# A change to a kernel

A Trainium2 kernel in Tile for eight cores. Each change is traced through the code before it is run; then its result is given, and at the end why.

## The inputs

From the reference program:

~~~python
kernel_name = 'mk_recurrent_d1_jaxref_r4_0cc78c'
_drawn_inputs = setup_float32
def setup_float32(seed: int=0):
    np.random.seed(seed)
    _w = jnp.asarray
    def _L0_attn_setup():
        import jax, jax.numpy as jnp
        import numpy as np
        B, S, D = (2, 512, 1024)
        NH, NKV = (32, 8)
        HD = D // NH
        NREP = NH // NKV
        SCALE = HD ** (-0.5)
        key = jax.random.key(0)
        kx, kq, kk, kv, ko = jax.random.split(key, 5)
        s = 0.02
        return {'x': jax.random.normal(kx, (B, S, D), dtype=jnp.float32), 'wq': jax.random.normal(kq, (D, NH * HD), dtype=jnp.float32) * s, 'wk': jax.random.normal(kk, (D, NKV * HD), dtype=jnp.float32) * s, 'wv': jax.random.normal(kv, (D, NKV * HD), dtype=jnp.float32) * s, 'wo': jax.random.normal(ko, (NH * HD, D), dtype=jnp.float32) * s}
    _L0_attn_in = _L0_attn_setup()
    def _L0_ffn_setup():
        import jax, jax.numpy as jnp
        import numpy as np
        B, S, D, O, E, R = (2, 1024, 1024, 1024, 8, 16)
        TOP_K = 2
        SCALING = 32.0 / 16.0
        key = jax.random.key(0)
        k = jax.random.split(key, 6)
        x = jax.random.normal(k[0], (B, S, D), dtype=jnp.float32)
        W_base = jax.random.normal(k[1], (O, D), dtype=jnp.float32) * 0.02
        b_base = jax.random.normal(k[2], (O,), dtype=jnp.float32) * 0.02
        W_router = jax.random.normal(k[3], (E, D), dtype=jnp.float32) * 0.01
        lora_A = jax.random.normal(k[4], (E, R, D), dtype=jnp.float32) * (1.0 / np.sqrt(D))
        lora_B = jax.random.normal(k[5], (E, O, R), dtype=jnp.float32) * 0.02
        return {'x': x, 'W_base': W_base, 'b_base': b_base, 'W_router': W_router, 'lora_A': lora_A, 'lora_B': lora_B}
    _L0_ffn_in = _L0_ffn_setup()
    _d = {'L0_attn_x': _L0_attn_in['x'], 'L0_attn_wq': _L0_attn_in['wq'], 'L0_attn_wk': _L0_attn_in['wk'], 'L0_attn_wv': _L0_attn_in['wv'], 'L0_attn_wo': _L0_attn_in['wo'], 'L0_ffn_W_base': _L0_ffn_in['W_base'], 'L0_ffn_b_base': _L0_ffn_in['b_base'], 'L0_ffn_W_router': _L0_ffn_in['W_router'], 'L0_ffn_lora_A': _L0_ffn_in['lora_A'], 'L0_ffn_lora_B': _L0_ffn_in['lora_B']}
    _x0 = _d['L0_attn_x']
    _d['L0_attn_x'] = jax.random.normal(jax.random.fold_in(jax.random.key(0), 1), (2, 2048, 1024), dtype=_x0.dtype)
    del _x0
    return _d
def setup_float32(seed=0):
    import zlib
    import numpy as np
    out = dict(_drawn_inputs(seed))
    spreads = {}
    factors = {'L0_attn_wq': 8.0,
     'L0_attn_wk': 8.0,
     'L0_attn_wv': 3.862,
     'L0_attn_wo': 3.914,
     'L0_ffn_W_base': 4.694,
     'L0_ffn_b_base': 25.433,
     'L0_ffn_W_router': 8.0,
     'L0_ffn_lora_A': 8.0,
     'L0_ffn_lora_B': 8.0}
    for name, (base, spread) in spreads.items():
        noise = np.random.default_rng([zlib.crc32(name.encode()), seed]).standard_normal(out[name].shape)
        drawn = base * np.exp(spread * noise) if base else spread * noise
        out[name] = jnp.asarray(drawn.astype(out[name].dtype))
    for name, factor in factors.items():
        out[name] = (out[name] * factor).astype(out[name].dtype)
    return out
def setup_inputs():
    return {k: jnp.asarray(v).astype(jnp.bfloat16) for k, v in setup_float32(0).items()}
~~~

## The kernel

This version passes the check below. Lines that stand in the diff are not repeated here, as marked.

~~~python
import concourse.bass as bass
import concourse.tile as tile
from concourse import mybir
BF = mybir.dt.bfloat16
F32 = mybir.dt.float32
U32 = mybir.dt.uint32
AF = mybir.ActivationFunctionType
ALU = mybir.AluOpType
AX = mybir.AxisListType
ALL = ("core_a", "core_b", "hbm")
GROUP = [list(range(8))]
SCALE = 32.0 ** -0.5
SHIFT = 70.0 / SCALE
NEG = -1.0e30
def input_shard_spec():
    return {
        "L0_attn_wq": (None, ALL),
        "L0_attn_wk": (None, ALL),
        "L0_attn_wv": (None, ALL),
        "L0_ffn_W_base": (ALL, None),
        "L0_ffn_b_base": (ALL,),
        "L0_ffn_lora_B": (None, ALL, None),
    }
def kernel(tc, ins, outs):
    nc = tc.nc
    x = ins["L0_attn_x"].flatten_outer_dims() if hasattr(ins["L0_attn_x"], "flatten_outer_dims") else ins["L0_attn_x"][:, :, :].flatten_outer_dims()
    out = outs[0]
    pid = nc.sync.partition_id()
    row0 = pid * 128 + (pid // 4) * 1536
    from contextlib import ExitStack
    with ExitStack() as es:
        pool = lambda name, bufs: es.enter_context(tc.sbuf_pool(name=name, bufs=bufs))
        cst = pool("cst", 1)
        big = pool("big", 3)
# ... lines 35 to 41 stand in the diff
        def T(p, shape, dt, name, tag=None):
            return p.tile(shape, dt, name=name, tag=tag or name)
# ... lines 44 to 129 stand in the diff
            mv = T(sm, [128, 2], F32, "mv")
            nc.vector.bn_aggr(mv[:], st[:])
            vals = T(sm, [128, 3], F32, "vals")
            ve = T(sm, [128, 1], F32, "ve")
            nc.vector.tensor_scalar(ve[:], mv[:, 1:2], 1e-5, None, op0=ALU.add)
# ... lines 135 to 155 stand in the diff
            nc.tensor.matmul(pc[:, 0:128], onesq[:], wq[:, k, :], start=(k == 0), stop=(k == 7))
        for k in range(8):
            nc.tensor.matmul(pc[:, 128:192], onesq[:], wkv[:, k, :], start=(k == 0), stop=(k == 7))
        chi = T(cst, [128, 192], BF, "chi")
        nc.vector.tensor_copy(chi[:], pc[:])
        clo = T(cst, [128, 192], F32, "clo")
        nc.vector.tensor_tensor(clo[:], pc[:], chi[:], op=ALU.subtract)
        nc.vector.tensor_scalar(clo[:], clo[:], cB[:], None, op0=ALU.mult)
# ... lines 164 to 172 stand in the diff
            return o9
        wbT = T(cst, [128, 10, 128], BF, "wbT")
# ... lines 175 to 181 stand in the diff
        pt = T(ps_m, [128, 2, 128], BF, "ptr2", tag="m")
# ... lines 183 to 254 stand in the diff
            mx = T(sm, [128, 4, 4], F32, "mx")
            for i in range(4):
                ps = T(ps_m, [128, 4, 128], F32, "psx", tag="m")
                nc.tensor.matmul(ps[:], qs[:, 128 * i:128 * i + 128], KT[b][:], start=True, stop=True)
                if p == 0 and i == 0:
                    tmp = T(ft, [128, 4, 128], F32, "tmpm", tag="f")
                    nc.vector.tensor_tensor(tmp[:], ps[:], cmask[:].rearrange("p (o q) -> p o q", o=1).to_broadcast([128, 4, 128]), op=ALU.add)
# ... lines 262 to 269 stand in the diff
            for i in range(4):
# ... lines 271 to 313 stand in the diff
            at = T(wk2, [128, 4, 4, 32], BF, "at")
            for i in range(2):
                sl = slice(2 * i, 2 * i + 2)
                nc.vector.reciprocal(rl[:, sl], acc[i][:, :, :, 32:33])
                nc.vector.tensor_tensor(at[:, sl], acc[i][:, :, :, 0:32], rl[:, sl].to_broadcast([128, 2, 4, 32]), op=ALU.mult)
            nc.vector.tensor_tensor(flag[:], flag[:], rl[:].rearrange("p a b c -> p (a b c)"), op=ALU.min)
            pa = T(ps_m, [128, 512], BF, "pa", tag="m")
            for i in range(4):
                nc.tensor.transpose(pa[:, 128 * i:128 * i + 128], at[:, i, :, :].rearrange("p h d -> p (h d)"), ident[:])
            nc.vector.tensor_copy(attT[p][:, b, :], pa[:])
        G = [T(cst, [128, 1024], BF, f"G{p}") for p in range(4)]
        def gate(p):
# ... lines 326 to 332 stand in the diff
            i8 = T(sm, [128, 8], U32, "i8")
            nc.vector.max_with_indices(m8[:], i8[:], lg[:])
            fi = T(sm, [128, 2], F32, "fi")
            nc.vector.tensor_copy(fi[:], i8[:, 0:2])
            e1 = T(sm, [128, 8], F32, "e1")
            nc.vector.tensor_scalar(e1[:], iota8[:], fi[:, 0:1], None, op0=ALU.is_equal)
            e2 = T(sm, [128, 8], F32, "e2")
            nc.vector.tensor_scalar(e2[:], iota8[:], fi[:, 1:2], None, op0=ALU.is_equal)
            d = T(sm, [128, 1], F32, "d")
            nc.vector.tensor_tensor(d[:], m8[:, 0:1], m8[:, 1:2], op=ALU.subtract)
            th = T(sm, [128, 1], F32, "th")
            nc.scalar.activation(th[:], d[:], AF.Tanh, scale=0.5)
            w1 = T(sm, [128, 2], F32, "w1")
            nc.vector.tensor_scalar(w1[:, 0:1], th[:], 1.0, None, op0=ALU.add)
            nc.vector.tensor_scalar(w1[:, 1:2], th[:], -1.0, 1.0, op0=ALU.mult, op1=ALU.add)
            nc.vector.tensor_scalar(e1[:], e1[:], w1[:, 0:1], None, op0=ALU.mult)
            wt = T(sm, [128, 8], F32, "wt")
            nc.vector.scalar_tensor_tensor(wt[:], e2[:], w1[:, 1:2], e1[:], op0=ALU.mult, op1=ALU.add)
            hw = T(sm, [128, 8, 16], BF, "hw")
            nc.vector.tensor_tensor(hw[:], pr_[:, 0:128].rearrange("p (e r) -> p e r", e=8), wt[:].rearrange("p (e o) -> p e o", o=1).to_broadcast([128, 8, 16]), op=ALU.mult)
            pfs = []
            hT = T(sm, [128, 128], BF, "hT")
            for n in range(2):
                pf = T(ps_m, [128, 512], F32, "pf", tag="m")
# ... lines 357 to 363 stand in the diff
                    nc.vector.tensor_copy(hT[:], pth[:])
                nc.tensor.matmul(pf[:], xT[p][:, 8, :], wball[:, 4 * n:4 * n + 4, 9, :], start=False, stop=False)
                nc.tensor.matmul(pf[:], hT[:], wball[:, 4 * n:4 * n + 4, 8, :], start=False, stop=True)
# ... lines 367 to 373 stand in the diff
            AR[p] = ar
            with tc.collective(replica_groups=GROUP, shared_outs=[ar[:]], sems=1) as cc:
                (s,) = cc.sems
                inc = cc.remote_dma_broadcast_einops(ar[:], attT[p][:].rearrange("p b (j t) -> p (b j) t", t=128), remote_sem=s, rearrange="R p S f -> S p R f")
                cc.wait_inc(s, inc, acquire=[ar[:]])
        def finish(p):
            ar = AR[p]
            yo = T(wk2, [128, 1024], BF, "yo")
            for n in range(2):
                sl = slice(512 * n, 512 * n + 512)
                pp = T(ps_m, [128, 512], F32, "pp", tag="m")
# ... lines 385 to 395 stand in the diff
                inc = cc.remote_dma_broadcast_einops(oa[:], yo[:], remote_sem=s, repeat="R p f -> S p R f")
                cc.wait_inc(s, inc, acquire=[oa[:]])
# ... lines 398 to 444 stand in the diff
~~~

## The check

Each version is built for the chip and then run in the instruction-level simulator with its race detector on. The run must end, and the outputs must be finite and agree with the reference within bounds. A version can fail by a data race, a semaphore race, a deadlock, NaN or inf, wrong values, a read of memory that it has not written, or a refusal by the build. The simulator fills memory that was never written with NaN and refuses most reads of bytes that still belong to an earlier tile. Tile gives a tile its slot at its first write; tiles of one tag take their slots in the order in which the code first writes them, while other ready work may be reordered; a deadlock over slots is found when the kernel is built.

## Change 1, to the kernel above

~~~diff
--- before.py
+++ after.py
@@ -35,7 +35,7 @@
         wk2 = pool("wk2", 2)
         ft = pool("ft", 5)
         sm = pool("sm", 2)
-        ptp = pool("ptp", 7)
+        ptp = pool("ptp", 6)
         ps_s = es.enter_context(tc.psum_pool(name="ps_s", bufs=2))
         ps_o = es.enter_context(tc.psum_pool(name="ps_o", bufs=1))
         ps_m = es.enter_context(tc.psum_pool(name="ps_m", bufs=2))
@@ -44,86 +44,54 @@
         xo = [T(cst, [128, 1024], BF, f"xo{p}") for p in range(4)]
         for p in range(4):
             nc.sync.dma_start(out=xo[p][:], in_=x[bass.ds(row0 + p * 512, 128), :])
+        wkv = T(cst, [128, 8, 64], BF, "wkv")
+        nc.sync.dma_start(out=wkv[:, :, 0:32], in_=ins["L0_attn_wk"][:, :].rearrange("(k p) c -> p k c", p=128))
+        nc.sync.dma_start(out=wkv[:, :, 32:64], in_=ins["L0_attn_wv"][:, :].rearrange("(k p) c -> p k c", p=128))
         wq = T(cst, [128, 8, 128], BF, "wq")
-        nc.scalar.dma_start(out=wq[:], in_=ins["L0_attn_wq"][:, :].rearrange("(k p) c -> p k c", p=128))
-        wkv = T(cst, [128, 8, 64], BF, "wkv")
-        nc.scalar.dma_start(out=wkv[:, :, 0:32], in_=ins["L0_attn_wk"][:, :].rearrange("(k p) c -> p k c", p=128))
-        nc.scalar.dma_start(out=wkv[:, :, 32:64], in_=ins["L0_attn_wv"][:, :].rearrange("(k p) c -> p k c", p=128))
+        nc.sync.dma_start(out=wq[:], in_=ins["L0_attn_wq"][:, :].rearrange("(k p) c -> p k c", p=128))
         wb_in = T(wk2, [128, 1024], BF, "wb_in", tag="yo")
-        nc.scalar.dma_start(out=wb_in[:], in_=ins["L0_ffn_W_base"][:, :])
+        nc.sync.dma_start(out=wb_in[:], in_=ins["L0_ffn_W_base"][:, :])
         lb_in = T(cst, [128, 8, 16], BF, "lb_in")
-        nc.scalar.dma_start(out=lb_in[:], in_=ins["L0_ffn_lora_B"][:, :, :].rearrange("e o r -> o e r"))
+        nc.sync.dma_start(out=lb_in[:], in_=ins["L0_ffn_lora_B"][:, :, :].rearrange("e o r -> o e r"))
         bcol = T(cst, [128, 1], BF, "bcol")
-        nc.scalar.dma_start(out=bcol[:], in_=ins["L0_ffn_b_base"][:].rearrange("(o a) -> o a", a=1))
+        nc.sync.dma_start(out=bcol[:], in_=ins["L0_ffn_b_base"][:].rearrange("(o a) -> o a", a=1))
         la_in = T(wk2, [128, 1024], BF, "la_in", tag="yo")
-        nc.scalar.dma_start(out=la_in[:], in_=ins["L0_ffn_lora_A"][:, :, :].flatten_outer_dims())
+        nc.sync.dma_start(out=la_in[:], in_=ins["L0_ffn_lora_A"][:, :, :].flatten_outer_dims())
         wr_in = T(ft, [8, 1024], BF, "wr_in", tag="f")
-        nc.scalar.dma_start(out=wr_in[:], in_=ins["L0_ffn_W_router"][:, :])
+        nc.sync.dma_start(out=wr_in[:], in_=ins["L0_ffn_W_router"][:, :])
         wo = T(cst, [128, 8, 1024], BF, "wo")
-        ident = T(cst, [128, 128], BF, "ident")
-        nc.gpsimd.memset(ident[:], 0.0)
-        nc.gpsimd.affine_select(out=ident[:], in_=ident[:], pattern=[[-1, 128]], compare_op=ALU.not_equal, fill=1.0, base=0, channel_multiplier=1)
-        cmask = T(cst, [128, 128], F32, "cmask")
-        nc.gpsimd.memset(cmask[:], 0.0)
-        nc.gpsimd.affine_select(out=cmask[:], in_=cmask[:], pattern=[[-1, 128]], compare_op=ALU.is_ge, fill=NEG, base=0, channel_multiplier=1)
-        MA = T(cst, [128, 128], BF, "MA")
-        MB = T(cst, [128, 128], BF, "MB")
-        nc.gpsimd.memset(MA[:], 1.0)
-        nc.gpsimd.memset(MB[:], -30000.0)
-        for g in range(2):
-            r = slice(64 * g, 64 * g + 64)
-            nc.gpsimd.affine_select(out=MA[r, :], in_=MA[r, :], pattern=[[1, 128]], compare_op=ALU.is_ge, fill=0.0, base=-1, channel_multiplier=-2)
-            nc.gpsimd.affine_select(out=MB[r, :], in_=MB[r, :], pattern=[[-1, 128]], compare_op=ALU.is_ge, fill=0.0, base=0, channel_multiplier=2)
-        iota8 = T(cst, [128, 8], F32, "iota8")
-        nc.gpsimd.iota(iota8[:], pattern=[[1, 8]], base=0, channel_multiplier=0, allow_small_or_imprecise_dtypes=True)
-        ones1 = T(cst, [1, 128], BF, "ones1")
-        nc.vector.memset(ones1[:], 1.0)
-        cA = T(cst, [128, 1], F32, "cA")
-        cB = T(cst, [128, 1], F32, "cB")
-        sel = T(cst, [128, 128], BF, "sel")
-        nc.gpsimd.memset(cA[:], 0.0)
-        nc.gpsimd.memset(cB[:], 0.0)
-        nc.gpsimd.memset(sel[:], 0.0)
-        for tl, r, v, n in ((cA, 0, -1.0, 1), (cA, 3, -1.0, 1), (cB, 6, -1.0, 1), (sel, 1, 1.0, 128), (sel, 4, 1.0, 128)):
-            nc.gpsimd.affine_select(out=tl[:], in_=tl[:], pattern=[[0, n]], compare_op=ALU.not_equal, fill=v, base=-r, channel_multiplier=1)
-        onesq = T(cst, [128, 128], BF, "onesq")
-        nc.vector.memset(onesq[:], 1.0)
-        mhalf = T(cst, [128, 1], F32, "mhalf")
-        nc.vector.memset(mhalf[:], -0.5)
+        def const(shape, dt, name, fill, *sels, eng=None):
+            t = T(cst, shape, dt, name)
+            (eng or nc.gpsimd).memset(t[:], fill)
+            for pattern, cmp, v, base, cm, rows in sels:
+                nc.gpsimd.affine_select(out=t[rows, :], in_=t[rows, :], pattern=pattern, compare_op=cmp, fill=v, base=base, channel_multiplier=cm)
+            return t
+        def zeros(shape, name, eng):
+            t = T(cst, shape, BF, name)
+            fl = t[:]
+            if len(shape) == 3:
+                fl = fl.rearrange("p a b -> p (a b)")
+            eng.memset(fl.bitcast(U32), 0)
+            return t
+        full = slice(0, 128)
+        ident = const([128, 128], BF, "ident", 0.0, ([[-1, 128]], ALU.not_equal, 1.0, 0, 1, full))
+        S9 = [zeros([128, 128], f"S9{p}", nc.vector) for p in range(4)]
+        mhalf = const([128, 1], F32, "mhalf", -0.5, eng=nc.vector)
+        onesq = const([128, 128], BF, "onesq", 1.0, eng=nc.vector)
+        KT = [zeros([128, 4, 128], f"KT{b}", nc.vector) for b in range(2)]
+        mbt = [zeros([128, 4, 128], f"mbt{b}", nc.vector) for b in range(2)]
         KA = [T(cst, [128, 2048], BF, f"KA{b}") for b in range(2)]
-        QA = [[T(cst, [128, 2048], BF, f"QA{b}{pr}") for pr in range(2)] for b in range(2)]
         for b in range(2):
-            nc.gpsimd.memset(KA[b][:].bitcast(U32), 0)
-            nc.vector.memset(KA[b][32:33, :], 1.0)
-            nc.vector.memset(KA[b][96:97, :], 1.0)
-            for pr in range(2):
-                nc.gpsimd.memset(QA[b][pr][:].bitcast(U32), 0)
-        dmask = T(cst, [128, 128], BF, "dmask")
-        nc.gpsimd.memset(dmask[:], 3.0e38)
-        nc.gpsimd.affine_select(out=dmask[:], in_=dmask[:], pattern=[[1, 128]], compare_op=ALU.is_ge, fill=0.0, base=0, channel_multiplier=-1)
-        mbt = [T(cst, [128, 4, 128], BF, f"mbt{i}") for i in range(2)]
-        for i in range(2):
-            nc.gpsimd.memset(mbt[i][:].rearrange("p a b -> p (a b)").bitcast(U32), 0)
-        KT = [T(cst, [128, 4, 128], BF, f"KT{b}") for b in range(2)]
+            nc.gpsimd.memset(KA[b][:].bitcast(U32), 0x3F803F80)
+        QA = [[zeros([128, 2048], f"QA{b}{pr}", nc.gpsimd) for pr in range(2)] for b in range(1)]
         V = [T(cst, [128, 16, 34], BF, f"V{b}") for b in range(2)]
-        for b in range(2):
-            nc.gpsimd.memset(KT[b][:].rearrange("p a b -> p (a b)").bitcast(U32), 0)
-            nc.gpsimd.memset(V[b][:, :, 32:34], 2.0)
-        zero = T(cst, [128, 128], BF, "zero")
-        nc.gpsimd.memset(zero[:], 0.0)
-        flag = T(cst, [128, 16], F32, "flag")
-        nc.gpsimd.memset(flag[:], 1.0)
         xT = [T(cst, [128, 9, 128], BF, f"xT{p}") for p in range(4)]
         RS = [T(cst, [128, 2], F32, f"RS{p}") for p in range(4)]
-        S9 = [T(cst, [128, 128], BF, f"S9{p}") for p in range(2)]
-        for p in range(2):
-            nc.vector.memset(S9[p][:].bitcast(U32), 0)
-        xall = []
-        for p in range(4):
+        def own(p):
             pt = T(ps_m, [128, 8, 128], BF, "ptr", tag="m")
             for k in range(8):
                 nc.tensor.transpose(pt[:, k, :], xo[p][:, 128 * k:128 * k + 128], ident[:])
-            nc.vector.tensor_copy(xT[p][:, 0:8, :], pt[:])
+            nc.scalar.copy(xT[p][:, 0:8, :], pt[:])
             st = T(sm, [128, 2, 6], F32, "st")
             for h in range(2):
                 nc.vector.bn_stats(st[:, h, :], xo[p][:, 512 * h:512 * h + 512])
@@ -135,21 +103,48 @@
             nc.gpsimd.tensor_tensor(vals[:, 1:2], ve[:], mhalf[:], op=ALU.pow)
             nc.vector.tensor_copy(vals[:, 0:1], mv[:, 0:1])
             nc.vector.tensor_tensor(vals[:, 2:3], ve[:], vals[:, 1:2], op=ALU.mult)
-            nc.vector.tensor_copy(RS[p][:, 0:1], vals[:, 1:2])
-            nc.vector.tensor_scalar(RS[p][:, 1:2], vals[:, 1:2], 0.5, None, op0=ALU.mult)
-            s9 = S9[p % 2]
+            s9 = S9[p]
             nc.vector.tensor_copy(s9[:, 0:3], vals[:])
             nc.vector.tensor_tensor(s9[:, 3:6], vals[:], s9[:, 0:3], op=ALU.subtract)
             nc.vector.tensor_copy(s9[:, 6:7], vals[:, 0:1])
             pt = T(ps_m, [128, 128], BF, "ptr1", tag="m")
             nc.tensor.transpose(pt[:], s9[:], ident[:])
             nc.vector.tensor_copy(xT[p][:, 8, :], pt[:])
-            xa = T(big, [128, 8, 9, 128], BF, f"xa{p}", tag="big")
-            xall.append(xa)
-            with tc.collective(replica_groups=GROUP, shared_outs=[xa[:]], sems=1) as cc:
+            nc.vector.tensor_copy(RS[p][:, 0:1], vals[:, 1:2])
+            nc.vector.tensor_scalar(RS[p][:, 1:2], vals[:, 1:2], 0.5, None, op0=ALU.mult)
+        def gather(dst, src, between=None):
+            with tc.collective(replica_groups=GROUP, shared_outs=[dst[:]], sems=1) as cc:
                 (s,) = cc.sems
-                inc = cc.remote_dma_broadcast_einops(xa[:].rearrange("p r k t -> p r (k t)"), xT[p][:].rearrange("p k t -> p (k t)"), remote_sem=s, repeat="R p f -> S p R f")
-                cc.wait_inc(s, inc, acquire=[xa[:]])
+                inc = cc.remote_dma_broadcast_einops(dst[:].rearrange("p r k t -> p r (k t)"), src[:].rearrange("p k t -> p (k t)"), remote_sem=s, repeat="R p f -> S p R f")
+                if between is not None:
+                    between()
+                cc.wait_inc(s, inc, acquire=[dst[:]])
+        xall = [T(big, [128, 8, 9, 128], BF, f"xa{p}", tag="big") for p in range(3)]
+        C = {}
+        def later_constants():
+            own(1)
+            own(2)
+            C["sel"] = const([128, 128], BF, "sel", 0.0, ([[0, 128]], ALU.not_equal, 1.0, -1, 1, full), ([[0, 128]], ALU.not_equal, 1.0, -4, 1, full))
+            C["cA"] = const([128, 1], F32, "cA", 0.0, ([[0, 1]], ALU.not_equal, -1.0, 0, 1, full), ([[0, 1]], ALU.not_equal, -1.0, -3, 1, full))
+            C["cB"] = const([128, 1], F32, "cB", 0.0, ([[0, 1]], ALU.not_equal, -1.0, -6, 1, full))
+            C["cmask"] = const([128, 128], F32, "cmask", 0.0, ([[-1, 128]], ALU.is_ge, NEG, 0, 1, full))
+            g0, g1 = slice(0, 64), slice(64, 128)
+            C["MA"] = const([128, 128], BF, "MA", 1.0, *[([[1, 128]], ALU.is_ge, 0.0, -1, -2, g) for g in (g0, g1)])
+            C["MB"] = const([128, 128], BF, "MB", -30000.0, *[([[-1, 128]], ALU.is_ge, 0.0, 0, 2, g) for g in (g0, g1)])
+            C["dmask"] = const([128, 128], BF, "dmask", 3.0e38, ([[1, 128]], ALU.is_ge, 0.0, 0, -1, full))
+            for b in range(2):
+                nc.gpsimd.memset(V[b][:, :, 32:34], 2.0)
+            QA.append([zeros([128, 2048], f"QA1{pr}", nc.gpsimd) for pr in range(2)])
+            C["zero"] = const([128, 128], BF, "zero", 0.0)
+            C["flag"] = const([128, 16], F32, "flag", 1.0)
+            iota8 = T(cst, [128, 8], F32, "iota8")
+            nc.gpsimd.iota(iota8[:], pattern=[[1, 8]], base=0, channel_multiplier=0, allow_small_or_imprecise_dtypes=True)
+            C["iota8"] = iota8
+            own(3)
+        own(0)
+        gather(xall[0], xT[0], later_constants)
+        gather(xall[1], xT[1])
+        sel, cA, cB, cmask, MA, MB, dmask, zero, flag, iota8 = (C[n] for n in ("sel", "cA", "cB", "cmask", "MA", "MB", "dmask", "zero", "flag", "iota8"))
         w9 = T(cst, [128, 192], BF, "w9")
         pc = T(ps_m, [128, 192], F32, "pc", tag="m")
         for k in range(8):
@@ -164,9 +159,10 @@
         nc.vector.scalar_tensor_tensor(w9[:], chi[:], cA[:], clo[:], op0=ALU.mult, op1=ALU.add)
         def sum_columns(src, n, name):
             o9 = T(cst, [n, 128], BF, name)
-            nc.vector.memset(o9[:], 0.0)
+            nc.vector.memset(o9[:].bitcast(U32), 0)
             cs = T(sm, [n, 1], F32, name + "s")
-            nc.vector.tensor_reduce(cs[:], src, axis=AX.X, op=ALU.add, negate=True)
+            junk = T(wk2, [128, 1024], BF, "junk", tag="junk")
+            nc.scalar.activation(junk[0:n, :], src, AF.Copy, scale=-1.0, accum_out=cs[:])
             nc.vector.tensor_copy(o9[:, 0:1], cs[:])
             nc.vector.tensor_copy(o9[:, 3:4], cs[:])
             nc.vector.tensor_tensor(o9[:, 6:7], cs[:], o9[:, 0:1], op=ALU.subtract)
@@ -175,7 +171,7 @@
         pt = T(ps_m, [128, 8, 128], BF, "ptr", tag="m")
         for k in range(8):
             nc.tensor.transpose(pt[:, k, :], wb_in[:, 128 * k:128 * k + 128], ident[:])
-        nc.vector.tensor_copy(wbT[:, 0:8, :], pt[:])
+        nc.scalar.copy(wbT[:, 0:8, :], pt[:])
         o9 = sum_columns(wb_in[:], 128, "wb9")
         nc.vector.tensor_copy(o9[:, 2:3], bcol[:])
         nc.vector.tensor_copy(o9[:, 5:6], bcol[:])
@@ -183,72 +179,79 @@
         nc.tensor.transpose(pt[:, 0, :], lb_in[:].rearrange("o e r -> o (e r)"), ident[:])
         nc.tensor.transpose(pt[:, 1, :], o9[:], ident[:])
         nc.vector.tensor_copy(wbT[:, 8:10, :], pt[:])
+        gather(xall[2], xT[2])
         wball = T(cst, [128, 8, 10, 128], BF, "wball")
-        with tc.collective(replica_groups=GROUP, shared_outs=[wball[:]], sems=1) as cc:
-            (s,) = cc.sems
-            inc = cc.remote_dma_broadcast_einops(wball[:].rearrange("p r k t -> p r (k t)"), wbT[:].rearrange("p k t -> p (k t)"), remote_sem=s, repeat="R p f -> S p R f")
-            cc.wait_inc(s, inc, acquire=[wball[:]])
+        gather(wball, wbT)
         laT = T(cst, [128, 9, 136], BF, "laT")
         pt = T(ps_m, [128, 8, 128], BF, "ptr", tag="m")
         for k in range(8):
             nc.tensor.transpose(pt[:, k, :], la_in[:, 128 * k:128 * k + 128], ident[:])
-        nc.vector.tensor_copy(laT[:, 0:8, 0:128], pt[:])
+        nc.scalar.copy(laT[:, 0:8, 0:128], pt[:])
+        la9 = sum_columns(la_in[:], 128, "la9")
+        wr9 = sum_columns(wr_in[:], 8, "wr9")
         pt = T(ps_m, [128, 8, 8], BF, "ptr8", tag="m")
         for k in range(8):
             nc.tensor.transpose(pt[:, k, :], wr_in[:, 128 * k:128 * k + 128], ident[0:8, 0:8])
         nc.vector.tensor_copy(laT[:, 0:8, 128:136], pt[:])
-        la9 = sum_columns(la_in[:], 128, "la9")
-        wr9 = sum_columns(wr_in[:], 8, "wr9")
         pt = T(ps_m, [128, 136], BF, "ptr3", tag="m")
         nc.tensor.transpose(pt[:, 0:128], la9[:], ident[:])
         nc.tensor.transpose(pt[:, 128:136], wr9[:], ident[0:8, 0:8])
         nc.vector.tensor_copy(laT[:, 8, :], pt[:])
         QS = {}
-        def project(p):
+        RB = {}
+        def project_kv(p):
+            if p == 3:
+                xall.append(T(big, [128, 8, 9, 128], BF, "xa3", tag="big"))
+                gather(xall[3], xT[3])
             xa = xall[p]
             c = slice(512 * p, 512 * p + 512)
+            cp = nc.scalar.copy if p == 0 else nc.vector.tensor_copy
             rb = [None, None]
             for b in range(2):
                 prs = T(ps_m, [128, 512], F32, "prs", tag="m")
                 nc.tensor.matmul(prs[:], sel[:], xa[:, 4 * b:4 * b + 4, 8, :], start=True, stop=True)
                 rb[b] = T(ft, [128, 512], F32, f"rb{b}", tag="f")
-                nc.vector.tensor_copy(rb[b][:], prs[:])
-            yield
+                cp(rb[b][:], prs[:])
+                RB[b, p] = rb[b]
+            yield 2
             pkv = T(ps_m, [128, 512], F32, "pkv", tag="m")
             for k in range(9):
                 for b in range(2):
                     nc.tensor.matmul(pkv[64 * b:64 * b + 64, :], wkv[:, k, :] if k < 8 else w9[:, 128:192], xa[:, 4 * b:4 * b + 4, k, :], start=(k == 0), stop=(k == 8))
                 if k % 3 == 2:
-                    yield
+                    yield 3
             kvs = T(wk2, [128, 512], BF, "kvs")
             for b in range(2):
                 r = slice(64 * b, 64 * b + 64)
                 nc.vector.tensor_tensor(kvs[r, :], pkv[r, :], rb[b][r, :], op=ALU.mult)
             for b in range(2):
                 kr = slice(64 * b, 64 * b + 32)
-                nc.vector.tensor_copy(KA[b][0:32, c], kvs[kr, :])
-                nc.vector.tensor_copy(KA[b][64:96, c], kvs[kr, :])
                 if p == 0:
                     for g in range(4):
                         nc.vector.tensor_copy(KT[b][32 * g:32 * g + 32, g, :], kvs[kr, 0:128])
-            for b in range(2):
-                pq = T(ps_m, [128, 512], F32, "pq", tag="m")
-                for k in range(9):
-                    nc.tensor.matmul(pq[:], wq[:, k, :] if k < 8 else w9[:, 0:128], xa[:, 4 * b:4 * b + 4, k, :], start=(k == 0), stop=(k == 8))
-                    if k % 3 == 2:
-                        yield
-                qs = T(wk2, [128, 512], BF, f"qs{b}")
-                nc.vector.tensor_tensor(qs[:], pq[:], rb[b][:], op=ALU.mult)
-                QS[b, p] = qs
-                for h in range(4):
-                    nc.vector.tensor_copy(QA[b][h // 2][64 * (h % 2):64 * (h % 2) + 32, c], qs[32 * h:32 * h + 32, :])
-                if b == 0:
-                    pv = T(ps_m, [128, 4, 4, 32], BF, "pvt", tag="m")
-                    for j in range(4):
-                        nc.tensor.transpose(pv[:, j, :, :].rearrange("t a d -> t (a d)"), kvs[:, 128 * j:128 * j + 128], ident[:])
-                    for bb in range(2):
-                        nc.vector.tensor_copy(V[bb][:, 4 * p:4 * p + 4, 0:32], pv[:, :, 2 * bb + 1, :])
-                    yield
+                cp(KA[b][0:32, c], kvs[kr, :])
+                cp(KA[b][64:96, c], kvs[kr, :])
+            pv = T(ps_m, [128, 4, 4, 32], BF, "pvt", tag="m")
+            for j in range(4):
+                nc.tensor.transpose(pv[:, j, :, :].rearrange("t a d -> t (a d)"), kvs[:, 128 * j:128 * j + 128], ident[:])
+            for bb in range(2):
+                nc.vector.tensor_copy(V[bb][:, 4 * p:4 * p + 4, 0:32], pv[:, :, 2 * bb + 1, :])
+            yield 1
+        def project_q(p, b):
+            xa = xall[p]
+            c = slice(512 * p, 512 * p + 512)
+            cp = nc.scalar.copy if p == 0 else nc.vector.tensor_copy
+            pq = T(ps_m, [128, 512], F32, "pq", tag="m")
+            for k in range(9):
+                nc.tensor.matmul(pq[:], wq[:, k, :] if k < 8 else w9[:, 0:128], xa[:, 4 * b:4 * b + 4, k, :], start=(k == 0), stop=(k == 8))
+                if k % 3 == 2 and k < 8:
+                    yield 3
+            qs = T(wk2, [128, 512], BF, f"qs{b}")
+            nc.vector.tensor_tensor(qs[:], pq[:], RB[b, p][:], op=ALU.mult)
+            QS[b, p] = qs
+            for h in range(4):
+                cp(QA[b][h // 2][64 * (h % 2):64 * (h % 2) + 32, c], qs[32 * h:32 * h + 32, :])
+            yield 3
         def standin(p, b):
             qs = QS[b, p]
             c = slice(512 * p, 512 * p + 512)
@@ -262,8 +265,7 @@
                     nc.vector.tensor_reduce(mx[:, i, :], tmp[:], axis=AX.X, op=ALU.max)
                 else:
                     nc.vector.tensor_reduce(mx[:, i, :], ps[:], axis=AX.X, op=ALU.max)
-                if i % 2:
-                    yield
+                yield 1
             mb = mbt[b]
             nc.vector.tensor_scalar(mb[:].rearrange("p i (h z) -> p i h z", h=4)[:, :, :, 0], mx[:], SHIFT, -1.0, op0=ALU.add, op1=ALU.mult)
             pm = T(ps_m, [128, 512], BF, "pm", tag="m")
@@ -271,43 +273,64 @@
                 nc.tensor.transpose(pm[:, 128 * i:128 * i + 128], mb[:, i, :], ident[:])
             ms = T(wk2, [128, 512], BF, "ms")
             nc.vector.tensor_copy(ms[:], pm[:])
+            cp = nc.scalar.copy if p == 0 else nc.vector.tensor_copy
             for h in range(4):
                 r = 64 * (h % 2) + 32
-                nc.vector.tensor_copy(QA[b][h // 2][r:r + 1, c], ms[32 * h:32 * h + 1, :])
-            yield
+                cp(QA[b][h // 2][r:r + 1, c], ms[32 * h:32 * h + 1, :])
+            yield 1
         attT = {}
         acc = {}
         PT = {}
-        def scores(p, b, kb, pr):
-            off = max(0, 128 * (kb - 4 * p))
-            diag = kb >= 4 * p
-            mask = p == 0 and kb == 0
+        def units_of(p, b):
+            us = []
+            for kb in range(4 * p):
+                for pr in range(2):
+                    us.append([(kb, pr, 0, 0)])
+            d = 4 * p
+            us += [[(d, pr, 0, 0)] for pr in range(2)]
+            us += [[(d + 3, pr, 384, 0), (d + 1, pr, 128, 128)] for pr in range(2)]
+            us += [[(d + 2, 0, 256, 0), (d + 2, 1, 256, 256)]]
+            return us
+        def scores(p, b, unit):
             pS = T(ps_s, [128, 2, 512], F32, "pS")
-            for g in range(2):
-                r = slice(64 * g, 64 * g + 64)
-                nc.tensor.matmul(pS[:, g, off:512], KA[b][r, 128 * kb:128 * kb + 128], QA[b][pr][r, 512 * p + off:512 * p + 512], start=True, stop=not mask, tile_position=(64 * g, 0))
-            if mask:
+            P = T(ptp, [128, 2, 512], BF, "P")
+            diag = []
+            for kb, pr, off, at in unit:
+                n = 512 - off
+                mask = p == 0 and kb == 0
                 for g in range(2):
                     r = slice(64 * g, 64 * g + 64)
-                    nc.tensor.matmul(pS[:, g, off:off + 128], MA[r, :], MB[r, :], start=False, stop=True, tile_position=(64 * g, 0))
-            P = T(ptp, [128, 2, 512], BF, "P")
-            nc.scalar.activation(P[:, :, off:512], pS[:, :, off:512], AF.Exp, scale=SCALE)
+                    nc.tensor.matmul(pS[:, g, at:at + n], KA[b][r, 128 * kb:128 * kb + 128], QA[b][pr][r, 512 * p + off:512 * p + 512], start=True, stop=not mask, tile_position=(64 * g, 0))
+                if mask:
+                    for g in range(2):
+                        r = slice(64 * g, 64 * g + 64)
+                        nc.tensor.matmul(pS[:, g, 0:128], MA[r, :], MB[r, :], start=False, stop=True, tile_position=(64 * g, 0))
+                if kb >= 4 * p:
+                    diag.append(at)
+                for g in range(2):
+                    PT[p, b, kb, 2 * pr + g] = (P, g, at - off)
+            nc.scalar.activation(P[:], pS[:], AF.Exp, scale=SCALE)
             if diag:
-                nc.vector.tensor_tensor(P[:, :, off:off + 128], P[:, :, off:off + 128], dmask[:].rearrange("p (o q) -> p o q", o=1).to_broadcast([128, 2, 128]), op=ALU.min)
-            PT[p, b, kb, pr] = P
-        def values(p, b, kb):
-            j = max(0, kb - 4 * p)
-            if kb == 0:
+                n = len(diag)
+                st = diag[1] - diag[0] if n == 2 else 128
+                v = P[:].rearrange("p g (c q) -> p g c q", q=st)[:, :, 0:n, 0:128]
+                nc.vector.tensor_tensor(v, v, dmask[:].rearrange("p (a c q) -> p a c q", a=1, c=1).to_broadcast([128, 2, n, 128]), op=ALU.min)
+        def values(p, b, unit):
+            if unit[0][0] == 0 and unit[0][1] == 0:
                 if b == 0:
                     attT[p] = T(wk2, [128, 2, 512], BF, "attT")
                 acc[0] = T(ps_o, [128, 2, 4, 33], F32, "po")
                 acc[1] = T(ps_o, [128, 2, 4, 33], F32, "pl")
                 for t in range(2):
                     nc.tensor.matmul(acc[t][:].rearrange("p i h d -> p (i h d)"), zero[:], wq[:].rearrange("p k c -> p (k c)")[:, 0:264], start=True, stop=False)
-            for i in range(j, 4):
-                for h in range(4):
-                    nc.tensor.matmul(acc[i // 2][:, i % 2, h, :], PT[p, b, kb, h // 2][:, h % 2, 128 * i:128 * i + 128], V[b][:, kb, 0:33], start=False, stop=(kb == 4 * p + i and i % 2 == 1 and h == 3))
-            if kb == 4 * p + 3:
+            d = 4 * p
+            for kb, pr, off, at in unit:
+                for i in range(off // 128, 4):
+                    for h in (2 * pr, 2 * pr + 1):
+                        P, g, sh = PT[p, b, kb, h]
+                        c = sh + 128 * i
+                        nc.tensor.matmul(acc[i // 2][:, i % 2, h, :], P[:, g, c:c + 128], V[b][:, kb, 0:33], start=False, stop=(h == 3 and ((kb == d + 1 and i == 1) or (kb == d + 2 and i == 3))))
+            if unit[0][0] == d + 2:
                 normalise(p, b)
         def normalise(p, b):
             rl = T(sm, [128, 4, 4, 1], F32, "rl")
@@ -326,7 +349,7 @@
             pr_ = T(ps_m, [128, 136], F32, "prt", tag="m")
             for k in range(9):
                 nc.tensor.matmul(pr_[:], xT[p][:, k, :], laT[:, k, :], start=(k == 0), stop=(k == 8))
-            yield
+            yield 3
             lg = T(sm, [128, 8], F32, "lg")
             nc.vector.tensor_scalar(lg[:], pr_[:, 128:136], RS[p][:, 0:1], None, op0=ALU.mult)
             m8 = T(sm, [128, 8], F32, "m8")
@@ -357,7 +380,7 @@
                 for k in range(8):
                     nc.tensor.matmul(pf[:], xT[p][:, k, :], wball[:, 4 * n:4 * n + 4, k, :], start=(k == 0), stop=False)
                     if k % 3 == 2:
-                        yield
+                        yield 3
                 if n == 0:
                     pth = T(ps_m, [128, 128], BF, "pth", tag="m")
                     nc.tensor.transpose(pth[:], hw[:].rearrange("p e r -> p (e r)"), ident[:])
@@ -367,7 +390,7 @@
                 tt = T(ft, [128, 512], F32, "tt", tag="f")
                 nc.scalar.activation(tt[:], pf[:], AF.Tanh, scale=RS[p][:, 1:2])
                 nc.vector.scalar_tensor_tensor(G[p][:, 512 * n:512 * n + 512], tt[:], 1.0, pf[:], op0=ALU.add, op1=ALU.mult)
-                yield
+                yield 4
         AR = {}
         def exchange(p):
             ar = T(wk2, [128, 8, 128], BF, "ar")
@@ -385,11 +408,11 @@
                 for k in range(8):
                     nc.tensor.matmul(pp[:], ar[:, k, :], wo[:, k, sl], start=(k == 0), stop=(k == 7))
                     if k % 3 == 2:
-                        yield
+                        yield 3
                 y = T(ft, [128, 512], F32, "y", tag="f")
                 nc.vector.scalar_tensor_tensor(y[:], pp[:], RS[p][:, 0:1], G[p][:, sl], op0=ALU.mult, op1=ALU.mult)
                 nc.vector.tensor_tensor(yo[:, sl], y[:], xo[p][:, sl], op=ALU.add)
-                yield
+                yield 2
             oa = T(big, [128, 8, 1024], BF, f"oa{p}", tag="big")
             with tc.collective(replica_groups=GROUP, shared_outs=[oa[:]], sems=1) as cc:
                 (s,) = cc.sems
@@ -398,47 +421,59 @@
             for b in range(2):
                 nc.sync.dma_start(out=out[b, 512 * p:512 * p + 512, :].rearrange("(j t) o -> t j o", t=128), in_=oa[:, 4 * b:4 * b + 4, :])
         def load_wo():
-            nc.sync.dma_start(out=wo[:], in_=ins["L0_attn_wo"][:, :].rearrange("(k p) c -> p k c", p=128))
-            yield
+            nc.scalar.dma_start(out=wo[:], in_=ins["L0_attn_wo"][:, :].rearrange("(k p) c -> p k c", p=128))
+            yield 0
         def run(*gens):
             for g in gens:
                 for _ in g:
                     pass
-        def seq(*fs):
-            for f in fs:
-                yield from f()
-        L = lambda f, *a: (lambda: f(*a))
-        run(project(0), standin(0, 0), standin(0, 1))
-        work = {
-            0: [L(project, 1), L(standin, 1, 0), L(standin, 1, 1)],
-            1: [L(project, 2), L(standin, 2, 0), L(standin, 2, 1), L(load_wo), L(gate, 0)],
-            2: [L(project, 3), L(standin, 3, 0), L(standin, 3, 1), L(gate, 1), L(finish, 0)],
-            3: [L(gate, 2), L(finish, 1), L(gate, 3), L(finish, 2)],
-        }
-        count = {0: 19, 1: 19 + 9, 2: 19 + 9 + 6, 3: 30}
-        steps = [(p, b, kb) for p in range(4) for b in range(2) for kb in range(4 * p + 4)]
-        LAG = 2
-        done = []
+        def piece(p):
+            return [project_kv(p), project_q(p, 0), standin(p, 0)], [project_q(p, 1), standin(p, 1)]
+        first, second = piece(0)
+        run(*first)
+        queue = []
+        def add(deadline, *gens):
+            for g in gens:
+                queue.append((deadline, g))
+        def step(budget):
+            while queue and budget > 0:
+                c = next(queue[0][1], None)
+                if c is None:
+                    queue.pop(0)
+                else:
+                    budget -= c
+            return budget
+        units = [(p, b, u) for p in range(4) for b in range(2) for u in units_of(p, b)]
+        LAG = 4
         def pv(i):
-            p, b, kb = steps[i]
-            values(p, b, kb)
-            if b == 1 and kb == 4 * p + 3:
+            p, b, u = units[i]
+            values(p, b, u)
+            if b == 1 and u[0][0] == 4 * p + 2:
                 exchange(p)
-        for i, (p, b, kb) in enumerate(steps):
-            if b == 0 and kb == 0:
-                fill = seq(*work[p])
-                n_p = 2 * (4 * p + 4)
-                pace = 0.0
-            scores(p, b, kb, 0)
+        add((0, 1), *second)
+        a, b_ = piece(1)
+        add((1, 0), *a)
+        add((1, 1), *b_)
+        a, b_ = piece(2)
+        plan = {1: [((2, 0), a), ((2, 1), b_), ((2, 1), [load_wo(), gate(0), gate(1)])]}
+        a, b_ = piece(3)
+        plan[2] = [((3, 0), a), ((3, 1), b_), ((3, 1), [gate(2), finish(0), gate(3)])]
+        plan[3] = [((9, 9), [finish(1), finish(2)])]
+        rate = {0: 3.0, 1: 3.0, 2: 2.2, 3: 0.6}
+        carry = 0.0
+        for i, (p, b, u) in enumerate(units):
+            if i == 0 or (p, b) != units[i - 1][:2]:
+                while queue and queue[0][0] <= (p, b):
+                    run(queue.pop(0)[1])
+                if b == 0:
+                    for dl, gens in plan.get(p, []):
+                        add(dl, *gens)
+            scores(p, b, u)
             if i >= LAG:
                 pv(i - LAG)
-            scores(p, b, kb, 1)
-            pace += count[p] / n_p
-            while pace >= 1:
-                pace -= 1
-                next(fill, None)
-            if b == 1 and kb == 4 * p + 3:
-                run(fill)
-        for i in range(len(steps) - LAG, len(steps)):
+            carry = min(step(carry + rate[p]), 3.0)
+        for i in range(len(units) - LAG, len(units)):
             pv(i)
+        while queue:
+            run(queue.pop(0)[1])
         run(finish(3))
~~~

### Trace

1. Diff in order.
 - Pools: `ptp` 7→6.
 - Loads: weight DMAs move from `nc.scalar` to `nc.sync`, `wkv` first.
 - Constants: `const`/`zeros` helpers. `S9` grows 2→4, `ones1` goes, `KA` is filled with 0x3F803F80, and `QA[1]` and the masks are made in `later_constants`.
 - `own(p)`, `gather`: xa0..2 early, xa3 inside `project_kv(3)`, and work placed between a send and its wait.
 - `sum_columns`: ACT accumulate into a new `wk2` tag `junk`.
 - `project` split into `project_kv`/`project_q`, with `RB` tiles held in `ft`.
 - `scores`/`values`: units, packed diagonal, one `P` per unit.
 - Scheduler: queue, LAG 4, `load_wo` on scalar.

2. `KA` fill. Rows 0:32 and 64:96 are overwritten with keys by `cp(KA[b][0:32, c], ...)`. Rows 33..63 now hold 1.0 where they held 0. Do they add to the scores? The other operand, `QA`, is zero there (`zeros`), and only row 32 or 96 gets `ms`, so each product is 0. As bf16 pairs, 0x3F80 is 1.0. The word 0x3F803F80 spans bits 29 to 7, 23 significant bits, so even an fp32 path carries it exactly.

3. Names. `QA` is built with one entry and `QA.append` runs in `later_constants`, called by `gather(xall[0], ...)` before any `project_q`. `C[...]` is unpacked after that. `sel` is first read in `project_kv`, `cA`/`cB` in the w9 code, both later. `V[b][:, :, 32:34]` is filled before `values`. `wkv` is written whole by two DMAs.

4. `P` slots. `scores(i)` writes P number i, then `pv(i-4)` reads P number i−4. At i=4 the live tiles are 0..4, five of six. For p=0 each b has 2+2+1=5 units; for p=3, 24+5=29. `values` reads only `PT` entries of its own unit, so no older P is held. Six slots suffice.

5. Packed diagonal. Unit `[(d+3,pr,384,0),(d+1,pr,128,128)]` writes columns 0:128 and 128:512. Unit `[(d+2,0,256,0),(d+2,1,256,256)]` writes 0:256 and 256:512. The Exp over all of `pS` therefore meets written data. Does the second start=True harm the first part? The Trainium skill (PSUM) says `first_mm` clears bits, not data, and nothing accumulates onto the first part afterwards. The accumulating mask case is only kb=0, p=0, whose unit holds one entry. Row tile g always goes to bank g, so different row tiles use different banks.

6. Mask indices. For d+3/d+1, `diag=[0,128]`, st=128, and v covers 0:128 and 128:256, which are the i=3 and i=1 blocks. For d+2, st=256, and v covers 0:128 and 256:384, the i=2 block of each pair. In `values`, c = at−off+128·i: for d+3, i=3, c = −384+384 = 0; for d+1, i=3, c = 384. Both match the score layout. The last unit is d+2, which stops acc[1] at i=3, h=3; acc[0] stops at kb d+1, i=1, h=3 in the preceding unit. `normalise` follows.

7. PSUM slots. `pS` takes 2×2 banks, `po`/`pl` two, `m` two: eight. A generator paused with `pkv`, `pq`, `pf` or `pp` holds one `m` slot, and `normalise` needs one for `pa`, which it frees itself. `gate` needs `pf` plus `pth` inside one stretch. No `m` tile is first written while two older ones are still to be read.

8. `big` and `ft`. xa3 takes xa0's slot; the readers of xa0 (`project_kv(0)`, `project_q(0,·)`) come earlier in the code. oa0 and later follow the same order. In `ft`, even two `RB` tiles plus `tmpm` would take only three of five.

9. SBUF space: `junk` adds 2×2048, `S9` adds 512, while `ptp` returns 2048 and `ones1` 256. The net is +2304 bytes per partition. All tiles are visible, so a sum can be formed.
 - `cst`, large: xo 8192, wo 16384, QA 16384, KA 8192, G 8192, wball 20480, xT 9216 = 87040.
 - `cst`, middle: wq 2048, wkv 1024, mbt 2048, KT 2048, V 2176, wbT 2560, laT 2448, S9 1024 = 15376; running 102416.
 - `cst`, rest: eight tiles of 256 (lb_in, ident, MA, MB, dmask, zero, sel, onesq) 2048; cmask 512; w9 384, chi 384, clo 768; wb9, la9, wr9 768; running 107280. Small columns (flag 64, iota8 32, RS 32, cA, cB, mhalf, bcol) 142: 107422.
 - `big`: 3×18432 = 55296.
 - `wk2`: (yo 2048, junk 2048, kvs 1024, qs0 1024, qs1 1024, ms 1024, attT 2048, at 1024, ar 2048 = 13312)×2 = 26624.
 - `ft`: 5×2048 = 10240. `ptp`: 6×2048 = 12288.
 - `sm`: about 940×2 = 1880 unpadded.
 - Total: 107422+55296+26624+10240+12288+1880 = 213750.

10. Limit. The Trainium skill (SBUF) gives 224 KiB active less 16 KiB descriptor scratch, about 208 KiB = 212992. The new total is 758 bytes over before any padding. With each tile padded to 32 bytes per partition, `cst` becomes 107648 and `sm` 2432, making 214528, which is 1536 over. Does the same count refuse the passing version? It gives 213750−2304 = 211446 unpadded, 212224 padded: both fit, the latter with 768 bytes spare. The method thus agrees with the version that builds.

11. Could a slot be saved? `junk` has its own tag, `tag="junk"`, so it shares nothing with `yo`; `wk2` has two buffers, so it costs 4096 although it lives only during setup. `cst` tiles each have their own name and persist with the pool. Nothing printed closes a pool early: all enter one `ExitStack`. The sum stands, and the one looseness is the "about" in the 208 KiB figure.

12. Remaining places. `nc.scalar.activation(junk[0:n, :], src, AF.Copy, scale=-1.0, accum_out=cs[:])` has SBUF operands, and an accumulator output is a documented ACT feature. `nc.scalar.copy` reading PSUM is legal. The `min` has at most three free dims per operand. Work between send and wait writes other xT tiles, not the gathered destination.

13. Weighing: order, indices and PSUM use hold. The space total exceeds the usable SBUF by 0.75 to 1.5 KiB, and that is met at build, before any instruction runs. The forecast is a refusal for lack of SBUF space; the doubt is whether the usable bytes are exactly 212992.

Verdict before the run: the build refuses it (chance of passing: 27 in 100).

### Result

The version was refused by the build.

~~~text
ValueError: Not enough space for pool "ptp" with 12 kb per partition, max_allocated=0 in MemoryType.SB. There was 10.34375 kb per partition left
Pool allocated at kernel.py:38
~~~

## Trying a fix

Steps 9 to 11 found it: pool "ptp" asks 12 kb and 10.34375 is left, so 1696 bytes are missing, against 1536 estimated in step 10. The fault is the separate `tag="junk"`, costing 4096. Sharing the equally large, later-used `attT` slots supplies this; `yo` would wait on `wb_in`.

~~~diff
--- before.py
+++ after.py
@@ -162,5 +162,5 @@
             nc.vector.memset(o9[:].bitcast(U32), 0)
             cs = T(sm, [n, 1], F32, name + "s")
-            junk = T(wk2, [128, 1024], BF, "junk", tag="junk")
+            junk = T(wk2, [128, 1024], BF, "junk", tag="attT")
             nc.scalar.activation(junk[0:n, :], src, AF.Copy, scale=-1.0, accum_out=cs[:])
             nc.vector.tensor_copy(o9[:, 0:1], cs[:])
~~~

Dropping the tag returns 4 kb, leaving 14.34375 kb for a pool of 12. The three `junk` tiles are written before any `attT`, nobody reads them, and each frees its slot after its activation, so no cycle arises. The remaining risk is a hidden fault: `exchange(2)` may be emitted before `finish(0)` has read all of the first `ar`, whose slot it needs. The reads of the first `ar` in `finish(0)` do not depend on the new `ar`, so a pass is likelier. Chance of passing: 77 in 100.

The patched version passed the check.

The run confirms that 4096 bytes returned to the pools are enough and that the shared `attT` slots raise no deadlock or race in the check; the patched version was not run on a chip. The patch cures the fault. It gives up only the separate slots: early `attT` writes now wait for the `junk` activations. The feared wait of `exchange(2)` on `finish(0)` caused no failure. No other place needs mending.

## Why change 1 failed

Each tag reserves `bufs` slots of its largest tile, and all pools open together must fit the partition. The rule shows in the code's arithmetic and the message; the 208 KiB figure is a skill page's, given as approximate. Before the change, no `junk` tag and two fewer `S9` tiles, less the 256 bytes of `ones1`, left 14944 bytes for a `ptp` of 14336, so 608 to spare.

On a chip. The build refuses this version, so no program exists and nothing reaches a chip.

The trace in hindsight. Steps 9 to 11 decided it: the tile sum, the limit, and the separate `junk` tag, for the right cause.

Step 10, "1536 over", is 160 bytes low, and its "768 bytes spare" for the passing version is 608 by the message's figures. Step 13, "0.75 to 1.5 KiB": 1.65625 KiB. The padded tile sum before `ptp`, 202240, recounts correctly; what takes the other 160 bytes the message does not say.

The result settles step 13's doubt over the limit: usable space was no larger than assumed. Step 7's claim about the `m` slots rests on no traced schedule, and the build error does not test it; the patched version keeps that code and passed, so those slots raised no deadlock.

To carry over. When a change adds a tile under a new tag in a nearly full SBUF, multiply it by its tag's `bufs` and sum all SBUF pools open together in bytes, padded, against about 208 KiB; a reused tag whose slots are already that large adds nothing.
